# A change to a kernel

A Trainium2 kernel in raw Bass. Each change is traced through the code before it is run; then its result is given, and at the end why.

## The inputs

From the reference program:

~~~python
kernel_name = 'mk_seq_preln_d2_jaxref_r8_2521b6'
~~~

The reference program's inputs, by name, type and shape:

~~~text
L0_attn_x: float32 [2, 1024, 128]
L0_attn_w_qkv: float32 [384, 128]
L0_attn_w_proj: float32 [128, 128]
L0_attn_b_proj: float32 [128]
L0_attn_w_dwc: float32 [128, 3]
L0_attn_b_dwc: float32 [128]
L0_ffn_router_w: float32 [8, 128]
L0_ffn_w1: float32 [8, 128, 512]
L0_ffn_w2: float32 [8, 512, 128]
L1_attn_Wa: float32 [128, 128]
L1_attn_Wx: float32 [128, 128]
L1_attn_ba: float32 [128]
L1_attn_bx: float32 [128]
L1_attn_Lam: float32 [128]
L1_ffn_router_scale: float32 [128]
L1_ffn_router_w: float32 [128, 8]
L1_ffn_gating_w: float32 [8, 2, 256, 128]
L1_ffn_linear_w: float32 [8, 256, 128]
L1_ffn_per_expert_scale: float32 [8]
~~~

## The kernel

This version passes the check below. Parts that the changes do not touch are left out, as marked.

~~~python
import concourse.bass as bass
from concourse import mybir
from contextlib import ExitStack
BATCH, SEQ, CH = 2, 1024, 128
TOKENS = BATCH * SEQ
P = 128
TILES = TOKENS // P
TG = 4
GROUPS = TILES // TG
GT = TG * P
BT = TILES // BATCH
BG = GROUPS // BATCH
HEADS = 16
HD = CH // HEADS
FOCUS_EPS = 1e-6
LN_EPS = 1e-5
RMS_EPS = 1e-6
EXPERTS, TOP = 8, 2
HID0, HID1 = 512, 256
SLOT_TILES = TOKENS * TOP // P + EXPERTS - 1
PEEL, STEPS = 3, 6
ROUNDS = (SLOT_TILES - PEEL - 1) // STEPS
LAST = PEEL + ROUNDS * STEPS
EARLY = -((EXPERTS * (P - 1) - BT * P * TOP) // P)
assert PEEL + STEPS <= EARLY
SEGMENTS = 2 * EXPERTS
REG = TOKENS + P
DUMP = EXPERTS * REG
DUMP_TILES = SLOT_TILES - TOKENS * TOP // P + 1
XROWS = DUMP + DUMP_TILES * P
XW = CH + 2
NO_ROW = 1 << 20
# ... lines 33 to 39 stand in the diff
C_DWC, C_BDWC, C_BA, C_BX, C_LAM, C_RS, C_R0, C_R1, C_END = 0, 3, 4, 5, 6, 7, 8, 16, 24
def two_layers(nc, x, wqkv, wproj, cols, rows, wpack, wa, wx, out, upto=99):
    f32, f32r, i32, u32 = mybir.dt.float32, mybir.dt.float32r, mybir.dt.int32, mybir.dt.uint32
    ALU, ACT, AX = mybir.AluOpType, mybir.ActivationFunctionType, mybir.AxisListType
# ... lines 44 to 47 left out
    ys_d = [nc.dram_tensor(f"expert_out{l}", [TOP * TOKENS, CH], f32).ap() for l in range(2)]
    ctx = ExitStack()
    with ctx:
        def sb(name, shape, dt=f32):
            return ctx.enter_context(nc.sbuf_tensor(name, shape, dt))
        def sem(name):
            return ctx.enter_context(nc.semaphore(name))
        X = sb("X", [P, TILES, CH])
        XN = sb("XN", [P, TILES, CH])
        XNT = sb("XNT", [P, GROUPS, GT])
        BQ = sb("BQ", [P, 2, GROUPS, GT])
# ... lines 59 to 66 stand in the diff
        WP = sb("WP", [P, CH])
        WK = sb("WK", [P, 3, CH])
        WA = sb("WA", [P, CH])
        WX = sb("WX", [P, CH])
        COLS = sb("COLS", [P, C_END])
# ... lines 72 to 83 left out
        SBASE = sb("SBASE", [P, SEGMENTS + 1])
        ESTEP = sb("ESTEP", [P, SEGMENTS])
        SOFF = sb("SOFF", [P, 2, SEGMENTS + 1])
        SLEN = sb("SLEN", [P, 2, SEGMENTS])
        SEND = sb("SEND", [P, 2, SEGMENTS + 1])
        SROW = sb("SROW", [P, 2, SEGMENTS + 1])
        SDIF = sb("SDIF", [P, 2, SEGMENTS])
        JIDX = sb("JIDX", [P, SLOT_TILES])
# ... lines 92 to 96 left out
        EPSC = sb("EPSC", [P, 1])
        ST = sb("ST", [P, 4, TILES, 6])
        MV = sb("MV", [P, 4, TILES, 2])
        VE = sb("VE", [P, 5, TILES])
        RSTD = sb("RSTD", [P, 5, TILES])
        ALAM = sb("ALAM", [P, 1])
        RSC = sb("RSC", [P, EXPERTS])
        RMS = sb("RMS", [P, TILES])
        LG = sb("LG", [P, 2, TILES, EXPERTS])
        V8 = sb("V8", [P, 2, TILES, 8])
        I8 = sb("I8", [P, 2, TILES, 8], u32)
        IF = sb("IF", [P, 2, TILES, TOP])
        OH = sb("OH", [P, 2, TILES, TOP, EXPERTS])
        M = sb("M", [P, 2, BATCH, EXPERTS, BT])
        MC = sb("MC", [P, 2, BATCH, EXPERTS, BT])
        EX = sb("EX", [P, 2, TILES, 8])
        PR = sb("PR", [P, 2, TILES, 8])
        SP8 = sb("SP8", [P, 2, BT, EXPERTS])
        SPP = sb("SPP", [P, 2, BT, TOP, EXPERTS])
        SPS = sb("SPS", [P, 2, BT, TOP, EXPERTS])
        WARM = sb("WARM", [P, 2])
# ... lines 118 to 128 stand in the diff
        XH = [sb(f"XH{i}", [P, P], f32r) for i in range(3)]
        XL = [sb(f"XL{i}", [P, P], f32r) for i in range(3)]
        H = [xn[:, i * HID0:(i + 1) * HID0] for i in range(3)]
        G0 = [xnt[:, 512 + i * HID1:512 + (i + 1) * HID1] for i in range(3)]
        HH = [sb(f"HH{i}", [P, HID0], f32r) for i in range(3)]
        HL = [sb(f"HL{i}", [P, HID0], f32r) for i in range(3)]
        YS = [xnt[:, 1280 + i * CH:1280 + (i + 1) * CH] for i in range(3)]
        bank = [ctx.enter_context(nc.psum_tensor(f"bank{i}", [P, 512], f32)) for i in range(8)]
        Q, K = BQ[:, 0], BQ[:, 1]
        v_bank = [bank[3], bank[7]] * 2
# ... lines 139 to 146 stand in the diff
                at += low * UP_COLS
                return W[:, at:at + CHUNK]
            pairs = W[:, 2 * at:2 * (at + CHUNK)].rearrange("p (n two c) -> p n two c", two=2, c=CH)
            return pairs[:, :, low, :]
# ... lines 151 to 155 left out
        names = """x0 x1 x2 x3 wqkv wproj small wawx const dest wraw0 wraw1 whi wlo dumped out
          xnT_ps xnT q k v rq rk q2 k2 q3 k3 s3 r3 vr kv kvb
          num rden ot oT_ps o proj xb x1a bias_ps bias wk bd rsc alam
# ... lines 159 to 161 left out
        for n in """stats aggr ve rstd norm xs0 xs1 xs2 xt xh xl h1 gel h ht hh hl y ys yo0 yo1 yo2
              meta sent yrow ylo ysfree""".split():
            s[n] = sem("s_" + n)
        for l in range(2):
            for n in """nT_ps nT logit_ps lg exps ex sel rank_ps slot row copy scat0 scat1 rows padrow pads table
              mse rms sum
              yl0 yl1 yl2 yl3 res chain""".split():
# ... lines 169 to 177 left out
        def pipeline(engine, step):
# ... lines 179 to 183 left out
            for c in range(LAST, SLOT_TILES):
                step(c, None)
        def sp_ffn(sp, l):
            B, RB = l * SLOT_TILES, l * 16 * (SLOT_TILES // 3)
            sp.wait_ge(s[f"rows_{l}"], 1)
            sp.wait_ge(s[f"scat0_{l}"], 16 * BT * TOP)
# ... lines 190 to 201 left out
            sp.wait_ge(s[f"scat1_{l}"], 16 * BT * TOP)
# ... lines 203 to 208 left out
            for u in range(3):
                sp.wait_ge(s[f"yo{u}"], RB + 16 * (SLOT_TILES // 3))
# ... lines 211 to 217 left out
        def _(sp):
# ... lines 219 to 246 left out
            done = {1: "x1a", 2: "x1a", 3: "res_0", 4: "xc"}.get(upto, "res_1")
            for g in range(GROUPS):
                sp.wait_ge(s[done], g + 1)
                sp.dma_start(out_v[:, g * TG:(g + 1) * TG, :], X[:, g * TG:(g + 1) * TG, :]
                             ).then_inc(s["out"], 16)
            sp.wait_ge(s["out"], 16 * GROUPS)
        def pool_rstd(pool, l, g):
            sl = slice(g * TG, (g + 1) * TG)
            pool.wait_ge(s["ve"], l * GROUPS + g + 1)
# ... lines 256 to 285 left out
        def pool_sum(pool, l, g):
            pool.wait_ge(s[f"yl{g}_{l}"], 16 * TOP)
            nc.gpsimd.tensor_tensor(Q[:, g], Q[:, g], K[:, g], ALU.add).then_inc(s[f"sum_{l}"], 1)
        @block.gpsimd
        def _(pool):
            g_ = nc.gpsimd
# ... lines 292 to 303 left out
            const(g_.memset(PAD[:, :], 0.0))
            const(g_.affine_select(out=IDENT[:, :], in_=IDENT[:, :], compare_op=ALU.not_equal, fill=1.0,
                                   base=0, pattern=[[-1, P]], channel_multiplier=1), False)
            const(g_.affine_select(out=NLOWER[:, :], in_=NLOWER[:, :], compare_op=ALU.is_ge, fill=0.0,
                                   base=0, pattern=[[-1, P]], channel_multiplier=1), False)
            const(g_.memset(RESET[:, :, 0:1], 0.0), False)
            hm = HEADM[:, :].rearrange("p (h d) -> p h d", d=HD)
            const(g_.affine_select(out=hm, in_=hm, compare_op=ALU.is_ge, fill=0.0,
                                   base=0, pattern=[[-HD, HEADS], [0, HD]], channel_multiplier=1))
            const(g_.affine_select(out=hm, in_=hm, compare_op=ALU.is_ge, fill=0.0,
                                   base=HD - 1, pattern=[[HD, HEADS], [0, HD]], channel_multiplier=-1), False)
            const(g_.memset(PAD[:, CH:CH + 1], float(NO_ROW)), False)
            for b in range(BATCH):
                const(g_.memset(O[:, b, 0:1], 0.0), False)
                const(g_.memset(O[:, b, SEQ + 1:SEQ + 2], 0.0), False)
            const(g_.memset(EPSC[:, :], FOCUS_EPS), False)
            const(g_.iota(IOTA8[:, :], pattern=[[1, EXPERTS]], base=0, channel_multiplier=0,
                          allow_small_or_imprecise_dtypes=True), False)
            const(g_.iota(SBASE[:, 0:SEGMENTS].rearrange("p (a e) -> p a e", a=2),
                          pattern=[[0, 2], [REG, EXPERTS]], base=0, channel_multiplier=0,
                          allow_small_or_imprecise_dtypes=True), False)
            const(g_.memset(SBASE[:, SEGMENTS:], float(DUMP)), False)
            const(g_.memset(ESTEP[:, :], 1.0), False)
            const(g_.memset(SOFF[:, :, :], 0.0), False)
            const(g_.memset(SEND[:, :, 0:1], 0.0))
            const(g_.memset(ESTEP[:, EXPERTS - 1:EXPERTS], float(1 - EXPERTS)), False)
            const(g_.memset(ESTEP[:, SEGMENTS - 1:], 0.0), False)
            const(g_.iota(EBASE[:, :], pattern=[[REG, EXPERTS]], base=0, channel_multiplier=0,
                          allow_small_or_imprecise_dtypes=True), False)
            const(g_.iota(JIDX[:, :], pattern=[[1, SLOT_TILES]], base=0, channel_multiplier=0,
                          allow_small_or_imprecise_dtypes=True))
            assert c[0] == NC_TOTAL, c[0]
            for g in range(GROUPS):
                pool_rstd(pool, 0, g)
            wl = [0]
            def low(n, end=LOW_POOL):
                for _ in range(n):
                    k = wl[0]
                    if k >= end:
                        return
                    wl[0] += 1
                    pool.wait_ge(s["whi"], k + 1)
# ... lines 346 to 366 stand in the diff
                pool_rstd(pool, 1, 2)
                pool_rstd(pool, 1, 3)
                pool_scatter(pool, 0, 0, range(2, BT))
                pool_scatter(pool, 0, 1, range(BT))
            if upto >= 3:
                pool_ffn(pool, 0)
                if upto == 3:
                    for g in range(GROUPS):
                        pool_sum(pool, 0, g)
            if upto >= 4:
# ... lines 377 to 381 left out
                def gated_in(g):
                    pool.wait_ge(s["i"], g + 1)
                    g_.tensor_tensor(K[:, g], K[:, g], XNT[:, g], ALU.mult).then_inc(s["ix"], 1)
                gated_in(0)
                gated_in(1)
            if upto == 4:
                gated_in(2)
                gated_in(3)
            if upto >= 5:
# ... lines 391 to 403 left out
                for g in range(GROUPS):
                    pool_sum(pool, 1, g)
        def act_copy(act, dst, src, sm):
            nc.scalar.activation(dst, src, ACT.Copy).then_inc(s[sm], 1)
# ... lines 408 to 410 left out
        def act_second(act, l, b):
            sl = slice(b * BT, (b + 1) * BT)
            act.wait_ge(s["norm"], (2 * l + 1) * TILES + BT * (b + 1))
# ... lines 414 to 418 left out
        def act_ffn(act, l):
# ... lines 420 to 431 left out
            def high(c, i):
                act.wait_ge(s["ht"], tile(c, i) + (B + 1))
                act_copy(act, HH[c % 3][:, 0:F], bank[4 + c % 2][:, 0:F], "hh")
# ... lines 435 to 439 left out
            def step(c, i):
                if c + 1 < SLOT_TILES:
# ... lines 442 to 445 left out
                if c >= 1:
                    high(c - 1, i)
            first(0, None)
            pipeline(act, step)
            weigh_low(SLOT_TILES - 3, None)
            high(SLOT_TILES - 1, None)
            weigh_low(SLOT_TILES - 2, None)
            weigh_low(SLOT_TILES - 1, None)
        @block.scalar
        def _(act):
            a_ = nc.scalar
# ... lines 457 to 462 left out
            def high(n, end=CHUNKS0):
                for _ in range(n):
                    k = wh[0]
                    if k >= end:
                        return
                    wh[0] += 1
                    act.wait_ge(s[f"wraw{k % 2}"], 16 * (k // 2 + 1))
                    act_copy(act, part(k, 0), chunk(k), "whi")
            act.wait_ge(s["bias_ps"], 1)
            act_copy(act, BIAS[:, :], bank[7][:, 0:CH + EXPERTS], "bias")
            def turned(g):
                act.wait_ge(s["xnT_ps"], g + 1)
                act_copy(act, XNT[:, g], bank[g % 2][:, :], "xnT")
# ... lines 476 to 516 stand in the diff
                high(CHUNKS0)
                act_second(act, 0, 1)
                act_exps(act, 0, 1)
                a_.activation(WARM[:, 0:1], EPSC[:, :], ACT.Gelu)
            if upto >= 3:
                act_ffn(act, 0)
            if upto >= 4:
                act.wait_ge(s["y"], SLOT_TILES)
                high(2, CHUNKS)
                act.wait_ge(s["small"], 32)
                a_.activation(ALAM[:, :], COLS[:, C_LAM:C_LAM + 1], ACT.Sigmoid).then_inc(s["alam"], 1)
                def turned_in(g):
                    act.wait_ge(s["t3_ps"], g + 1)
                    act_copy(act, XNT[:, g], bank[g % 2][:, :], "t3")
                def gates(g):
                    act.wait_ge(s["res_0"], g + 1)
                    act.wait_ge(s["r_ps"], g + 1)
                    a_.activation(Q[:, g], bank[2 + g % 2][:, :], ACT.Sigmoid,
                                  bias=COLS[:, C_BA:C_BA + 1]).then_inc(s["r"], 1)
                    act.wait_ge(s["i_ps"], g + 1)
                    a_.activation(K[:, g], bank[4 + g % 2][:, :], ACT.Sigmoid,
                                  bias=COLS[:, C_BX:C_BX + 1]).then_inc(s["i"], 1)
                def decay(groups):
                    for g in groups:
                        act.wait_ge(s["r"], g + 1)
                        a_.activation(Q[:, g], Q[:, g], ACT.Exp, scale=-float(np.log(8.0))).then_inc(s["e"], 1)
                def scale_in(groups):
                    for g in groups:
                        act.wait_ge(s["t2"], g + 1)
                        a_.activation(XN[:, g * TG:(g + 1) * TG], XN[:, g * TG:(g + 1) * TG],
                                      ACT.Sqrt, scale=-1.0, bias=ONES[:, 0:1]).then_inc(s["sq"], 1)
# ... lines 548 to 575 left out
        def transposes(pe, dst, src, g, ln, sm_out):
            for t in range(TG):
                if ln is not None:
                    pe.wait_ge(s["norm"], ln * TILES + g * TG + t + 1)
                last = nc.tensor.transpose(dst[:, t * P:(t + 1) * P], src(t), IDENT[:, :])
            last.then_inc(s[sm_out], 1)
        def pe_turn(pe, l, g):
            if l == 1 and g >= 2:
                pe.wait_ge(s["nT_1"], g - 1)
            transposes(pe, turn_bank[l][g], lambda t: PB[:, 0, g * TG + t, 0:CH], g, 2 * l + 1, f"nT_ps_{l}")
        def pe_logits(pe, l, b):
            if l == 1:
                pe.wait_ge(s["rsc"], 1)
            rw = COLS[:, C_R0:C_R0 + EXPERTS] if l == 0 else RSC[:, :]
            for g in range(b * BG, (b + 1) * BG):
                pe.wait_ge(s[f"nT_{l}"], g + 1)
                for t in range(TG):
                    at = ((g % BG) * TG + t) * EXPERTS
                    last = nc.tensor.matmul(logit_bank[l][b][:, at:at + EXPERTS], XNT[:, g, t * P:(t + 1) * P],
                                            rw, start=True, stop=True)
            last.then_inc(s[f"logit_ps_{l}"], 1)
        def pe_rank(pe, l, b):
            pe.wait_ge(s[f"sel_{l}"], b + 1)
            o = rank_bank[l][b][:, 0:BT * EXPERTS].rearrange("p (t e) -> p t e", e=EXPERTS)
            nc.tensor.matmul(o, NLOWER[:, :], M[:, l, b].rearrange("p e t -> p t e"), start=True, stop=False)
            nc.tensor.matmul(o, ONES[:, :], MC[:, l, b].rearrange("p e t -> p t e"), start=False, stop=(b == 0))
            n = rank_bank[l][b][:, BT * EXPERTS:(BT + 1) * EXPERTS]
            before = MC[:, l, 0, :, BT - 1]
            if b == 1:
                nc.tensor.matmul(o, ONES[:, :], before.unsqueeze(1).to_broadcast([P, BT, EXPERTS]),
                                 start=False, stop=True)
            last = nc.tensor.matmul(n, ONES[:, :], before, start=True, stop=(b == 0))
            if b == 1:
                last = nc.tensor.matmul(n, ONES[:, :], MC[:, l, 1, :, BT - 1], start=False, stop=True)
            last.then_inc(s[f"rank_ps_{l}"], 1)
        def pe_ffn(pe, l):
# ... lines 612 to 657 left out
            def step(c, i):
                if c + 1 < SLOT_TILES:
                    xpose(c + 1, i)
                else:
                    pe.wait_ge(s["xl"], B + SLOT_TILES)
# ... lines 663 to 667 left out
                if c + 1 < SLOT_TILES:
# ... lines 669 to 673 left out
            hxpose(SLOT_TILES - 1, None)
            down(SLOT_TILES - 2, None)
            down(SLOT_TILES - 1, None)
        @block.tensor
        def _(pe):
# ... lines 679 to 687 left out
            def turn(g):
                if g >= 2:
                    pe.wait_ge(s["xnT"], g - 1)
                transposes(pe, bank[g % 2], lambda t: XN[:, g * TG + t, :], g, 0, "xnT_ps")
            def project(g):
                if g == 0:
                    pe.wait_ge(s["wqkv"], 16)
                    pe.wait_ge(s["bias"], 1)
# ... lines 696 to 701 stand in the diff
                last.then_inc(s["k"], 1)
                if g >= 1:
                    pe.wait_ge(s["rq"], g)
                mm(bank[4][:, :], WQKV[:, 0:CH], XNT[:, g], start=True, stop=True).then_inc(s["q"], 1)
                if g >= 2:
                    pe.wait_ge(s["vr"], g - 1)
                for t in range(TG):
                    last = mm(v_bank[g][:, t * P:(t + 1) * P], XNT[:, g, t * P:(t + 1) * P],
                              WQKV[:, 2 * CH:3 * CH], start=True, stop=True)
                last.then_inc(s["v"], 1)
            def kv_sum(g):
                pe.wait_ge(s["k3"], g + 1)
                pe.wait_ge(s["vr"], g + 1)
                if g == 2:
                    pe.wait_ge(s["kvb"], 2)
                for t in range(TG):
                    last = mm(bank[5][:, 0:CH + HEADS], K[:, g, t * P:(t + 1) * P], VR[:, g % 2, t, :],
                              start=(g % 2 == 0 and t == 0), stop=(g % 2 == 1 and t == TG - 1))
                last.then_inc(s["kv"], 1)
# ... lines 721 to 731 stand in the diff
                    last = mm(den_bank[g][:, t * HEADS:(t + 1) * HEADS], q_t, KSB[:, g // 2], start=True, stop=True)
# ... lines 733 to 742 stand in the diff
                pe.wait_ge(s["xnT"], GROUPS)
                if g >= 2:
                    pe.wait_ge(s["x1a"], g - 1)
                    if upto >= 2:
                        pe.wait_ge(s["nT_0"], g - 1)
                b, first = g // 2, (g % 2) * GT
                for t in range(TG):
                    for k in range(3):
                        at = first + t * P + k
                        last = mm(bank[g % 2][:, t * P:(t + 1) * P], O[:, b, at:at + P], WK[:, k, :],
                                  start=(k == 0), stop=(k == 2))
                last.then_inc(s["proj"], 1)
# ... lines 755 to 786 stand in the diff
                pe_turn(pe, 0, 3)
                pe_logits(pe, 0, 1)
                pe_rank(pe, 0, 1)
            if upto >= 3:
                pe_ffn(pe, 0)
            if upto >= 4:
                pe.wait_ge(s["wawx"], 32)
                def turned_in(g):
                    if g >= 2:
                        pe.wait_ge(s["t3"], g - 1)
                    transposes(pe, bank[g % 2], lambda t: XN[:, g * TG + t, :], g, 2, "t3_ps")
                def gate_products(g):
# ... lines 799 to 801 left out
                    mm(bank[2 + g % 2][:, :], WA[:, :], XNT[:, g], start=True, stop=True).then_inc(s["r_ps"], 1)
                    mm(bank[4 + g % 2][:, :], WX[:, :], XNT[:, g], start=True, stop=True).then_inc(s["i_ps"], 1)
                def scanned(g):
# ... lines 805 to 807 left out
                    b, first = g // 2, 1 + (g % 2) * GT
                    transposes(pe, bank[6 + g % 2], lambda t: O[:, b, first + t * P:first + (t + 1) * P], g,
# ... lines 810 to 816 left out
                pe.wait_ge(s["ys"], SLOT_TILES)
# ... lines 818 to 821 left out
                pe.wait_ge(s["r"], GROUPS)
                pe.wait_ge(s["i"], GROUPS)
                if upto >= 5:
                    pe_turn(pe, 1, 0)
                    pe_turn(pe, 1, 1)
                    pe_logits(pe, 1, 0)
# ... lines 828 to 836 left out
        def ln_stats(v, l, g, src):
            for t in range(g * TG, (g + 1) * TG):
                nc.vector.bn_stats(ST[:, l, t], src(t)).then_inc(s["stats"], 1)
            for t in range(g * TG, (g + 1) * TG):
                v.wait_ge(s["stats"], l * TILES + t + 1)
                nc.vector.bn_aggr(MV[:, l, t], ST[:, l, t]).then_inc(s["aggr"], 1)
            v.wait_ge(s["aggr"], l * TILES + TG * (g + 1))
            sl = slice(g * TG, (g + 1) * TG)
            nc.vector.tensor_scalar_add(VE[:, l, sl], MV[:, l, sl, 1], LN_EPS).then_inc(s["ve"], 1)
        def ln_norm(v, l, g, src, dst):
            v.wait_ge(s["rstd"], l * GROUPS + g + 1)
            for t in range(g * TG, (g + 1) * TG):
                nc.vector.tensor_scalar(dst(t), src(t), MV[:, l, t, 0:1], RSTD[:, l, t:t + 1],
                                        ALU.subtract, ALU.mult).then_inc(s["norm"], 1)
        def dve_mse(v, b):
            sl = slice(b * BT, (b + 1) * BT)
            v.wait_ge(s["rstd"], 3 * GROUPS + BG * (b + 1))
            ve = VE[:, 4, sl]
            nc.vector.tensor_tensor(ve, MV[:, 3, sl, 1], RSTD[:, 3, sl], ALU.mult).then_inc(s["msq"], 1)
            v.wait_ge(s["msq"], 2 * b + 1)
            nc.vector.tensor_tensor(ve, ve, RSTD[:, 3, sl], ALU.mult).then_inc(s["msq"], 1)
            v.wait_ge(s["msq"], 2 * b + 2)
            nc.vector.tensor_scalar_add(ve, ve, RMS_EPS).then_inc(s["mse_1"], 1)
        def dve_route(v, l, b, chain):
            V = nc.vector
            sl = slice(b * BT, (b + 1) * BT)
            def link(ins):
                chain[0] += 1
                ins.then_inc(s[f"chain_{l}"], 1)
                v.wait_ge(s[f"chain_{l}"], chain[0])
            def plain(ins):
                chain[0] += 1
                ins.then_inc(s[f"chain_{l}"], 1)
            logit = logit_bank[l][b][:, 0:BT * EXPERTS].rearrange("p (t e) -> p t e", e=EXPERTS)
            v.wait_ge(s[f"logit_ps_{l}"], b + 1)
            V.tensor_copy(LG[:, l, sl], logit).then_inc(s[f"lg_{l}"], 1)
            v.wait_ge(s[f"lg_{l}"], b + 1)
            for t in range(b * BT, (b + 1) * BT):
                plain(V.max(V8[:, l, t], LG[:, l, t]))
            v.wait_ge(s[f"chain_{l}"], chain[0])
            for t in range(b * BT, (b + 1) * BT):
                plain(V.max_index(I8[:, l, t], V8[:, l, t], LG[:, l, t]))
            v.wait_ge(s[f"chain_{l}"], chain[0])
            link(V.tensor_copy(IF[:, l, sl], I8[:, l, sl, 0:TOP]))
            full = [P, BT, TOP, EXPERTS]
            link(V.tensor_tensor(OH[:, l, sl], IOTA8[:, :].unsqueeze(1).unsqueeze(1).to_broadcast(full),
                                 IF[:, l, sl].unsqueeze(3).to_broadcast(full), ALU.is_equal))
            link(V.tensor_tensor(M[:, l, b].rearrange("p e t -> p t e"), OH[:, l, sl, 0], OH[:, l, sl, 1], ALU.add))
            flat = "p e t -> p (e t)"
            V.tensor_tensor_scan(MC[:, l, b].rearrange(flat), RESET[:, :, :].rearrange(flat),
                                 M[:, l, b].rearrange(flat), 0.0, ALU.mult, ALU.add
                                 ).then_inc(s[f"sel_{l}"], 1)
            less = V.tensor_tensor(EX[:, l, sl], V8[:, l, sl], V8[:, l, sl, 0:1].to_broadcast([P, BT, 8]),
                                   ALU.subtract)
            if l == 0:
                less.then_inc(s["exps_0"], 1)
            else:
                plain(less)
                v.wait_ge(s["rms_1"], b + 1)
                link(V.tensor_scalar_mul(RMS[:, sl], RSTD[:, 4, sl], float(np.float32(CH) ** np.float32(-0.5))))
                V.tensor_tensor(EX[:, l, sl], EX[:, l, sl], RMS[:, sl].unsqueeze(2).to_broadcast([P, BT, 8]),
                                ALU.mult).then_inc(s["exps_1"], 1)
        def dve_slots(v, l, b, chain):
            V = nc.vector
            sl = slice(b * BT, (b + 1) * BT)
            def link(ins):
                chain[0] += 1
                ins.then_inc(s[f"chain_{l}"], 1)
                v.wait_ge(s[f"chain_{l}"], chain[0])
            v.wait_ge(s[f"rank_ps_{l}"], b + 1)
            rank = rank_bank[l][b][:, 0:BT * EXPERTS].rearrange("p (t e) -> p t e", e=EXPERTS)
            sp8, spp = SP8[:, b], SPP[:, b]
            full = [P, BT, TOP, EXPERTS]
            link(V.tensor_tensor(sp8, rank, EBASE[:, :].unsqueeze(1).to_broadcast([P, BT, EXPERTS]), ALU.add))
            link(V.tensor_tensor(spp, sp8.unsqueeze(2).to_broadcast(full), OH[:, l, sl], ALU.mult))
            with nc.allow_low_precision(reason="whole numbers below 2**24: exact"):
                V.tensor_reduce(SL[:, l, sl], spp, AX.X, ALU.add).then_inc(s[f"slot_{l}"], 1)
        def dve_weights(v, l, b, chain):
            V = nc.vector
            sl = slice(b * BT, (b + 1) * BT)
            def link(ins):
                chain[0] += 1
                ins.then_inc(s[f"chain_{l}"], 1)
                v.wait_ge(s[f"chain_{l}"], chain[0])
            full = [P, BT, TOP, EXPERTS]
            v.wait_ge(s[f"ex_{l}"], b + 1)
            pr = PR[:, l, sl]
            two = [P, BT, TOP]
            link(V.tensor_reduce(pr[:, :, 0:1], EX[:, l, sl], AX.X, ALU.add))
            link(V.reciprocal(pr[:, :, 1:2], pr[:, :, 0:1]))
            prob = pr[:, :, 2:4]
            link(V.tensor_tensor(prob, EX[:, l, sl, 0:TOP], pr[:, :, 1:2].to_broadcast(two), ALU.mult))
            link(V.tensor_tensor(pr[:, :, 4:5], prob[:, :, 0:1], prob[:, :, 1:2], ALU.add))
            if l == 1:
                link(V.tensor_scalar(pr[:, :, 6:7], pr[:, :, 4:5], 0.0, None, ALU.is_gt))
                link(V.tensor_tensor(pr[:, :, 4:5], pr[:, :, 4:5], pr[:, :, 6:7], ALU.mult))
                link(V.tensor_scalar(pr[:, :, 6:7], pr[:, :, 6:7], -1.0, 1.0, ALU.mult, ALU.add))
                link(V.tensor_tensor(pr[:, :, 4:5], pr[:, :, 4:5], pr[:, :, 6:7], ALU.add))
            link(V.reciprocal(pr[:, :, 5:6], pr[:, :, 4:5]))
            wt = PB[:, :, sl, CH + 1:CH + 2].rearrange("p k t a -> p t (k a)")
            if l == 0:
                V.tensor_tensor(wt, prob, pr[:, :, 5:6].to_broadcast(two), ALU.mult).then_inc(s["row_0"], 1)
            else:
                link(V.tensor_tensor(prob, prob, pr[:, :, 5:6].to_broadcast(two), ALU.mult))
                spp = SPS[:, b]
                link(V.tensor_tensor(spp, OH[:, l, sl],
                                     BIAS[:, CH:].unsqueeze(1).unsqueeze(1).to_broadcast(full), ALU.mult))
                link(V.tensor_reduce(pr[:, :, 6:8], spp, AX.X, ALU.add))
                V.tensor_tensor(wt, prob, pr[:, :, 6:8], ALU.mult).then_inc(s["row_1"], 1)
        def dve_early(v, l, chain):
            V = nc.vector
            def link(ins):
                chain[0] += 1
                ins.then_inc(s[f"chain_{l}"], 1)
                v.wait_ge(s[f"chain_{l}"], chain[0])
# ... lines 952 to 956 left out
        def dve_table(v, l, chain, weights_between):
            V = nc.vector
            def link(ins):
                chain[0] += 1
                ins.then_inc(s[f"chain_{l}"], 1)
                v.wait_ge(s[f"chain_{l}"], chain[0])
            v.wait_ge(s[f"rank_ps_{l}"], BATCH)
            n = rank_bank[l][1][:, BT * EXPERTS:(BT + 1) * EXPERTS]
            V.tensor_tensor(CNTI[:, l, 0], n, EBASE[:, :], ALU.add).then_inc(s[f"padrow_{l}"], 1)
# ... lines 966 to 987 left out
        def dve_ffn(v, l):
# ... lines 989 to 997 left out
            def weigh(c, i):
                v.wait_ge(s["ylo"], tile(c, i) + (B + 1))
                V.scalar_tensor_tensor(YS[c % 3][:, :], bank[6 + c % 2][:, 0:CH], META[:, l, column(c, i), 1],
                                       YS[c % 3][:, :], ALU.mult, ALU.add).then_inc(s["ys"], 1)
                V.tensor_copy(YROW[c % 3][:, :], META[:, l, column(c, i), 0]).then_inc(s["yrow"], 1)
            def gate(c, i):
                v.wait_ge(s["gel"], tile(c, i) + (B + 1))
                V.tensor_tensor(H[c % 3][:, 0:F], bank[1 + c % 3][:, F:2 * F], G0[c % 3][:, :], ALU.mult
# ... lines 1006 to 1010 left out
            def step(c, i):
                if c + 1 < SLOT_TILES:
# ... lines 1013 to 1021 left out
            weigh(SLOT_TILES - 3, None)
            hlow(SLOT_TILES - 1, None)
            weigh(SLOT_TILES - 2, None)
            weigh(SLOT_TILES - 1, None)
        def dve_residual(v, l, g):
            v.wait_ge(s[f"sum_{l}"], g + 1)
            sl = slice(g * TG, (g + 1) * TG)
            nc.vector.tensor_tensor(X[:, sl], X[:, sl], Q[:, g].rearrange("p (t c) -> p t c", t=TG), ALU.add
                                    ).then_inc(s[f"res_{l}"], 1)
        @block.vector
        def _(v):
            V = nc.vector
            xrow = lambda t: X[:, t, :]
            v.wait_ge(s["small"], 32)
            v.wait_ge(s["const"], NC_TOTAL)
# ... lines 1037 to 1049 stand in the diff
                v.wait_ge(s["s3"], g + 1)
                if g >= 2:
                    v.wait_ge(s["kv"], g - 1)
                V.reciprocal(VR[:, g % 2, :, CH:], S3[:, g % 2]).then_inc(s["r3"], 1)
                v.wait_ge(s["r3"], g + 1)
                v.wait_ge(s["v"], g + 1)
                full = [P, TG, HEADS, HD]
                V.tensor_tensor(VR[:, g % 2, :, 0:CH].rearrange("p t (h d) -> p t h d", d=HD),
                                v_bank[g][:, :].rearrange("p (t h d) -> p t h d", t=TG, d=HD),
                                VR[:, g % 2, :, CH:].unsqueeze(3).to_broadcast(full), ALU.mult).then_inc(s["vr"], 1)
            def kv_block(b):
                v.wait_ge(s["kv"], 2 * b + 2)
                V.tensor_tensor(KV[:, b], bank[5][:, 0:CH], HEADM[:, :], ALU.mult).then_inc(s["kvb"], 1)
                V.scalar_tensor_tensor(KSB[:, b], bank[5][:, CH:CH + HEADS], FOCUS_EPS, HEADM[:, 0:P:HD],
                                       ALU.add, ALU.mult).then_inc(s["kvb"], 1)
            def attended(g):
                v.wait_ge(s["num"], g + 1)
                V.reciprocal(RD[:, g % 2], den_bank[g][:, 0:TG * HEADS].rearrange(
                    "p (t h) -> p t h", t=TG)).then_inc(s["rden"], 1)
                v.wait_ge(s["rden"], g + 1)
                if g >= 2:
                    v.wait_ge(s["oT_ps"], g - 1)
                V.tensor_tensor(OTM[:, g % 2].rearrange("p t (h d) -> p t h d", d=HD),
                                num_bank[g][:, :].rearrange("p (t h d) -> p t h d", t=TG, d=HD),
                                RD[:, g % 2].unsqueeze(3).to_broadcast([P, TG, HEADS, HD]), ALU.mult
                                ).then_inc(s["ot"], 1)
            def projected(g):
                v.wait_ge(s["proj"], g + 1)
                v.wait_ge(s["xb"], g + 1)
                V.tensor_tensor(X[:, g * TG:(g + 1) * TG, :],
                                bank[g % 2][:, :].rearrange("p (t c) -> p t c", t=TG),
                                X[:, g * TG:(g + 1) * TG, :], ALU.add).then_inc(s["x1a"], 1)
            def stats(g):
                v.wait_ge(s[f"x{g}"], 16)
                ln_stats(v, 0, g, xrow)
            def norm(g):
                ln_norm(v, 0, g, xrow, lambda t: XN[:, t, :])
# ... lines 1087 to 1110 stand in the diff
            def stats_in(l, g, done, n):
                v.wait_ge(s[done], n)
                ln_stats(v, l, g, xrow)
            def low(first, end):
                for k in range(first, end):
                    v.wait_ge(s["whi"], k + 1)
                    v.wait_ge(s["wlo"], k)
# ... lines 1118 to 1123 stand in the diff
                projected(3)
            if upto >= 2:
# ... lines 1126 to 1138 stand in the diff
                stats_in(1, 2, "x1a", 3)
                stats_in(1, 3, "x1a", 4)
                ln_norm(v, 1, 2, xrow, pbrow)
                ln_norm(v, 1, 3, xrow, pbrow)
                low(LOW_POOL, LOW_POOL + 2)
                dve_route(v, 0, 1, chain)
                dve_weights(v, 0, 1, chain)
                dve_slots(v, 0, 1, chain)
                dve_table(v, 0, chain, lambda: low(LOW_POOL + 2, CHUNKS0))
            if upto >= 3:
                dve_ffn(v, 0)
                if upto == 3:
                    for g in range(GROUPS):
                        dve_residual(v, 0, g)
            if upto >= 4:
                v.wait_ge(s["y"], SLOT_TILES)
                low(CHUNKS0, CHUNKS0 + 2)
                def norm3(g):
                    ln_norm(v, 2, g, xrow, lambda t: XN[:, t, :])
# ... lines 1158 to 1163 left out
                def carried(g):
                    v.wait_ge(s["alam"], 1)
                    v.wait_ge(s["e"], g + 1)
                    V.tensor_scalar_mul(Q[:, g], Q[:, g], ALAM[:, :]).then_inc(s["at"], 1)
                    v.wait_ge(s["at"], g + 1)
                    at = Q[:, g].rearrange("p (t c) -> p t c", t=TG)
                    V.tensor_tensor(XN[:, g * TG:(g + 1) * TG], at, at, ALU.mult).then_inc(s["t2"], 1)
                def recurrence(g):
                    v.wait_ge(s["sq"], g + 1)
                    v.wait_ge(s["ix"], g + 1)
                    V.tensor_tensor(K[:, g], K[:, g], XN[:, g * TG:(g + 1) * TG].rearrange("p t c -> p (t c)"),
                                    ALU.mult).then_inc(s["bt"], 1)
# ... lines 1176 to 1180 left out
                    V.tensor_tensor_scan(O[:, b, first:first + GT], Q[:, g], K[:, g],
                                         0.0 if g % 2 == 0 else O[:, b, first - 1:first],
                                         ALU.mult, ALU.add).then_inc(s["yscan"], 1)
                def added(g):
                    v.wait_ge(s["yT"], g + 1)
                    V.tensor_tensor(X[:, g * TG:(g + 1) * TG, :],
                                    bank[6 + g % 2][:, :].rearrange("p (t c) -> p t c", t=TG),
                                    X[:, g * TG:(g + 1) * TG, :], ALU.add).then_inc(s["xc"], 1)
# ... lines 1189 to 1200 left out
            if upto >= 5:
                chain = [0]
# ... lines 1203 to 1263 left out
~~~

## The check

Each version is built for the chip and then run in the instruction-level simulator with its race detector on. The run must end, and the outputs must be finite and agree with the reference within bounds. A version can fail by a data race, a semaphore race, a deadlock, NaN or inf, wrong values, a read of memory that it has not written, or a refusal by the build. The simulator fills memory that was never written with NaN and refuses most reads of bytes that still belong to an earlier tile. The race detector takes semaphore waits and drains, with what follows from them, as order. Queue order serves between TensorE's matmuls and transposes, except in the row-tile case below; on another engine it does not order a compute instruction's write after an earlier compute instruction's read, whatever the distance. It also counts as data races, when nothing orders them, two engines on one PSUM bank and 32-partition quadrant, reads included; two matmuls from different row tiles of one tiling mode into one bank and quadrant; and two Pool instructions in which different Q7 cores both read or both write the same 16 partitions, the cores being counted from each operand's start partition. A wait on an engine's compute instruction covers its earlier compute instructions. Most reads of SBUF or PSUM bytes last written under another tensor's name are refused, padding included.

## Change 1, to the kernel above

~~~diff
--- before.py
+++ after.py
@@ -33,7 +33,7 @@
 CHUNK = 1024
 WCOLS = EXPERTS * (HID0 + HID0 + 2 * HID1 + HID1)
 CHUNKS = WCOLS // CHUNK
-LOW_POOL = 5
+LOW_POOL = 4
 CHUNKS0 = EXPERTS * 2 * HID0 // CHUNK
 WRES = EXPERTS * 2 * HID0
 UP_COLS = EXPERTS * 512
@@ -59,8 +59,6 @@
         O = sb("O", [P, BATCH, SEQ + 2])
         PBF = sb("PBF", [P, TOP * TILES * XW])
         PB = PBF[:, :].rearrange("p (k t c) -> p k t c", k=TOP, t=TILES)
-        SQ = PBF[:, 0:4 * GT].rearrange("p (a b n) -> p a b n", a=2, b=2)
-        OTM = PBF[:, 4 * GT:6 * GT].rearrange("p (b t c) -> p b t c", b=2, t=TG)
         W = sb("W", [P, 2 * WRES], f32r)
         RAW = sb("RAW", [P, 2, CHUNK])
         WQKV = sb("WQKV", [P, 3 * CH])
@@ -118,11 +116,15 @@
         SL = sb("SL", [P, 2, TILES, TOP], i32)
         CNT = sb("CNT", [P, 2, 4, EXPERTS])
         CNTI = sb("CNTI", [P, 2, 3, EXPERTS], i32)
-        TE = sb("TE", [P, 2, SLOT_TILES * SEGMENTS])
+        TEF = sb("TEF", [P, 2 * SLOT_TILES * SEGMENTS])
+        TE = TEF[:, :].rearrange("p (a n) -> p a n", a=2)
+        OTM = TEF[:, 0:2 * GT].rearrange("p (b t c) -> p b t c", b=2, t=TG)
         TR = sb("TR", [P, 3, SLOT_TILES])
         TBL = sb("TBL", [P, 2, 2, SLOT_TILES], i32)
         xnt = XNT[:, :, :].rearrange("p g n -> p (g n)")
         xn = XN[:, :, :].rearrange("p t c -> p (t c)")
+        SQK = [XN[:, 0:TG], XNT[:, 0], XN[:, 0:TG], XN[:, 2 * TG:3 * TG]]
+        SQQ = [XN[:, TG:2 * TG], XNT[:, 1], XN[:, TG:2 * TG], XN[:, 3 * TG:]]
         XS = [xnt[:, i * XW:(i + 1) * XW] for i in range(3)]
         META = sb("META", [P, 2, SLOT_TILES, 2])
         YROW = [sb(f"YROW{i}", [P, 1], i32) for i in range(3)]
@@ -139,8 +141,8 @@
         num_bank = [bank[6], bank[4]] * 2
         den_bank = [bank[2], bank[1], bank[2], bank[5]]
         turn_bank = [[bank[0], bank[1], bank[3], bank[7]], [bank[0], bank[1]] * 2]
-        logit_bank = [[bank[6], bank[2]], [bank[2], bank[3]]]
-        rank_bank = [[bank[4], bank[5]], [bank[4], bank[5]]]
+        logit_bank = [[bank[3], bank[2]], [bank[2], bank[3]]]
+        rank_bank = [[bank[7], bank[5]], [bank[4], bank[5]]]
         def part(c, low):
             at = (c if c < CHUNKS0 else c - CHUNKS0) * CHUNK
             if at < UP_COLS:
@@ -346,21 +348,21 @@
                     g_.tensor_tensor(part(k, 1), chunk(k), part(k, 0).bitcast(f32), ALU.subtract
                                      ).then_inc(s["wlo"], 1)
             pool.wait_ge(s["bias"], 1)
+            g_.iota(PB[:, :, :, CH:CH + 1].rearrange("p k t a -> p k (t a)"),
+                    pattern=[[TOKENS, TOP], [P, TILES]], base=0, channel_multiplier=1,
+                    allow_small_or_imprecise_dtypes=True).then_inc(s["dest"], 1)
             for g in range(GROUPS):
                 pool.wait_ge(s["norm"], TG * (g + 1))
                 g_.tensor_tensor(X[:, g * TG:(g + 1) * TG, :], X[:, g * TG:(g + 1) * TG, :],
                                  BIAS[:, 0:CH].unsqueeze(1).to_broadcast([P, TG, CH]), ALU.add
                                  ).then_inc(s["xb"], 1)
-                low(1)
+                if g >= 1:
+                    low(1)
             if upto < 2:
                 low(CHUNKS0)
             if upto >= 2:
                 pool_rstd(pool, 1, 0)
                 pool_rstd(pool, 1, 1)
-                pool.wait_ge(s["o"], GROUPS)
-                g_.iota(PB[:, :, :, CH:CH + 1].rearrange("p k t a -> p k (t a)"),
-                        pattern=[[TOKENS, TOP], [P, TILES]], base=0, channel_multiplier=1,
-                        allow_small_or_imprecise_dtypes=True).then_inc(s["dest"], 1)
                 low(1)
                 pool.wait_ge(s["dest"], 1)
                 pool_scatter(pool, 0, 0, range(0, 2))
@@ -476,41 +478,46 @@
             def squares(g):
                 act.wait_ge(s["k"], g + 1)
                 a_.activation(K[:, g], bank[2][:, :], ACT.Relu).then_inc(s["rk"], 1)
-                act.wait_ge(s["rk"], g + 1)
-                if g >= 2:
-                    act.wait_ge(s["k3"], g - 1)
-                a_.activation(SQ[:, 1, g % 2], K[:, g], ACT.Square, bias=EPSC[:, :]).then_inc(s["k2"], 1)
                 act.wait_ge(s["q"], g + 1)
                 a_.activation(Q[:, g], bank[4][:, :], ACT.Relu).then_inc(s["rq"], 1)
-                act.wait_ge(s["rq"], g + 1)
-                if g >= 2:
-                    act.wait_ge(s["q3"], g - 1)
-                a_.activation(SQ[:, 0, g % 2], Q[:, g], ACT.Square, bias=EPSC[:, :]).then_inc(s["q2"], 1)
+                if g == 1:
+                    act.wait_ge(s["v"], 2)
+                if g == 2:
+                    act.wait_ge(s["q3"], 1)
+                for src, dst, ready, done in ((K, SQK, "rk", "k2"), (Q, SQQ, "rq", "q2")):
+                    act.wait_ge(s[ready], g + 1)
+                    x = src[:, g] if g == 1 else src[:, g].rearrange("p (t c) -> p t c", t=TG)
+                    a_.activation(dst[g], x, ACT.Square, bias=EPSC[:, :]).then_inc(s[done], 1)
             def attention_out(g):
                 act.wait_ge(s["oT_ps"], g + 1)
-                act_copy(act, O[:, g // 2, 1 + (g % 2) * GT:1 + (g % 2 + 1) * GT], v_bank[g][:, :],
+                act_copy(act, O[:, g // 2, 1 + (g % 2) * GT:1 + (g % 2 + 1) * GT], num_bank[g][:, :],
                          "o")
             turned(0)
-            for g in range(GROUPS):
-                if g + 1 < GROUPS:
-                    turned(g + 1)
-                squares(g)
-                if g < 2:
-                    high(1)
+            turned(1)
+            squares(0)
+            squares(1)
+            turned(2)
             high(1)
+            squares(2)
+            high(1)
+            turned(3)
             attention_out(0)
             attention_out(1)
             high(1)
-            attention_out(2)
-            high(1)
-            attention_out(3)
+            squares(3)
+            if upto < 2:
+                attention_out(2)
+                attention_out(3)
             if upto < 2:
                 high(CHUNKS0)
             if upto >= 2:
                 act_turned(act, 0, 0)
                 act_turned(act, 0, 1)
                 act_second(act, 0, 0)
+                high(1)
                 act_exps(act, 0, 0)
+                attention_out(2)
+                attention_out(3)
                 high(2)
                 act_turned(act, 0, 2)
                 act_turned(act, 0, 3)
@@ -696,6 +703,9 @@
                 pe.wait_ge(s["xnT"], g + 1)
                 if g >= 1:
                     pe.wait_ge(s["rk"], g)
+                if g == 3:
+                    pe.wait_ge(s["rden"], 1)
+                    pe.wait_ge(s["o"], 2)
                 for t in range(TG):
                     last = mm(bank[2][:, t * P:(t + 1) * P], XNT[:, g, t * P:(t + 1) * P],
                               WQKV[:, CH:2 * CH], start=True, stop=True)
@@ -721,11 +731,10 @@
             def attend(g):
                 pe.wait_ge(s["kvb"], 2 * (g // 2 + 1))
                 pe.wait_ge(s["q3"], g + 1)
-                pe.wait_ge(s["rk"], GROUPS)
-                pe.wait_ge(s["rq"], GROUPS)
-                pe.wait_ge(s["xnT"], GROUPS)
+                pe.wait_ge(s["rk"], 3 if g < 2 else 4)
+                pe.wait_ge(s["rq"], 3 if g < 2 else 4)
                 if g >= 2:
-                    pe.wait_ge(s["ot"], g - 1)
+                    pe.wait_ge(s["o"], g - 1)
                 for t in range(TG):
                     q_t = Q[:, g, t * P:(t + 1) * P]
                     mm(num_bank[g][:, t * P:(t + 1) * P], q_t, KV[:, g // 2], start=True, stop=True)
@@ -733,10 +742,7 @@
                 last.then_inc(s["num"], 1)
             def turn_out(g):
                 pe.wait_ge(s["ot"], g + 1)
-                pe.wait_ge(s["vr"], GROUPS - 1 + g % 2)
-                if g >= 2:
-                    pe.wait_ge(s["o"], g - 1)
-                transposes(pe, v_bank[g], lambda t: OTM[:, g % 2, t, :], g, None, "oT_ps")
+                transposes(pe, num_bank[g], lambda t: OTM[:, g % 2, t, :], g, None, "oT_ps")
             def output(g):
                 pe.wait_ge(s["o"], 2 * (g // 2) + 2)
                 pe.wait_ge(s["wk"], 3)
@@ -755,32 +761,33 @@
             turn(0)
             turn(1)
             project(0)
-            turn(2)
             project(1)
             kv_sum(0)
-            turn(3)
+            turn(2)
+            kv_sum(1)
             project(2)
-            kv_sum(1)
-            project(3)
             attend(0)
             attend(1)
-            kv_sum(2)
             turn_out(0)
             turn_out(1)
-            kv_sum(3)
+            pe.wait_ge(s["rden"], 2)
+            turn(3)
             output(0)
             output(1)
+            project(3)
+            kv_sum(2)
+            if upto >= 2:
+                pe_turn(pe, 0, 0)
+                pe_turn(pe, 0, 1)
+                pe_logits(pe, 0, 0)
+            kv_sum(3)
+            if upto >= 2:
+                pe_rank(pe, 0, 0)
             attend(2)
             attend(3)
             turn_out(2)
             turn_out(3)
-            if upto >= 2:
-                pe_turn(pe, 0, 0)
-                pe_turn(pe, 0, 1)
-                pe_logits(pe, 0, 0)
             output(2)
-            if upto >= 2:
-                pe_rank(pe, 0, 0)
             output(3)
             if upto >= 2:
                 pe_turn(pe, 0, 2)
@@ -1037,13 +1044,13 @@
             V.tensor_scalar_mul(BD[:, :], ONES[:, :], COLS[:, C_BDWC:C_BDWC + 1]).then_inc(s["bd"], 1)
             V.tensor_scalar_mul(RSC[:, :], COLS[:, C_R1:C_R1 + EXPERTS], COLS[:, C_RS:C_RS + 1]
                                 ).then_inc(s["rsc"], 1)
-            def cube(src, g, i, ready, done):
+            def cube(src, g, squares, ready, done):
                 v.wait_ge(s[ready], g + 1)
-                V.scalar_tensor_tensor(src[:, g], src[:, g], FOCUS_EPS, SQ[:, i, g % 2], ALU.add, ALU.mult
-                                       ).then_inc(s[done], 1)
+                x = src[:, g] if g == 1 else src[:, g].rearrange("p (t c) -> p t c", t=TG)
+                V.scalar_tensor_tensor(x, x, FOCUS_EPS, squares[g], ALU.add, ALU.mult).then_inc(s[done], 1)
             def features(g):
-                cube(K, g, 1, "k2", "k3")
-                cube(Q, g, 0, "q2", "q3")
+                cube(K, g, SQK, "k2", "k3")
+                cube(Q, g, SQQ, "q2", "q3")
                 v.wait_ge(s["k3"], g + 1)
                 V.tensor_reduce(S3[:, g % 2], K[:, g].rearrange("p (t h d) -> p t h d", t=TG, d=HD), AX.X, ALU.add
                                 ).then_inc(s["s3"], 1)
@@ -1087,24 +1094,22 @@
             stats(0)
             stats(1)
             norm(0)
+            norm(1)
             stats(2)
-            norm(1)
+            norm(2)
+            features(0)
+            features(1)
+            kv_block(0)
+            stats(3)
+            norm(3)
             v.wait_ge(s["wproj"], 16)
             V.tensor_scalar_mul(WK[:, 0], WP[:, :], COLS[:, 0:1]).then_inc(s["wk"], 1)
             V.tensor_scalar_mul(WK[:, 2], WP[:, :], COLS[:, 2:3]).then_inc(s["wk"], 1)
             V.scalar_tensor_tensor(WK[:, 1], WP[:, :], COLS[:, 1:2], WP[:, :], ALU.mult, ALU.add
                                    ).then_inc(s["wk"], 1)
-            norm(2)
-            features(0)
-            stats(3)
-            norm(3)
-            features(1)
-            features(2)
-            kv_block(0)
             attended(0)
             attended(1)
-            features(3)
-            kv_block(1)
+            features(2)
             projected(0)
             projected(1)
             pbrow = lambda t: PB[:, 0, t, 0:CH]
@@ -1118,6 +1123,8 @@
                     V.tensor_tensor(part(k, 1), chunk(k), part(k, 0).bitcast(f32), ALU.subtract
                                     ).then_inc(s["wlo"], 1)
             if upto < 2:
+                features(3)
+                kv_block(1)
                 attended(2)
                 attended(3)
                 projected(2)
@@ -1126,13 +1133,15 @@
                 chain = [0]
                 stats_in(1, 0, "x1a", 1)
                 stats_in(1, 1, "x1a", 2)
+                ln_norm(v, 1, 0, xrow, pbrow)
+                ln_norm(v, 1, 1, xrow, pbrow)
+                features(3)
+                dve_route(v, 0, 0, chain)
+                kv_block(1)
+                dve_weights(v, 0, 0, chain)
+                dve_slots(v, 0, 0, chain)
                 attended(2)
                 attended(3)
-                ln_norm(v, 1, 0, xrow, pbrow)
-                ln_norm(v, 1, 1, xrow, pbrow)
-                dve_route(v, 0, 0, chain)
-                dve_weights(v, 0, 0, chain)
-                dve_slots(v, 0, 0, chain)
                 projected(2)
                 projected(3)
                 dve_early(v, 0, chain)
~~~

### Trace

1. Hunks in order.
 - `LOW_POOL` 5→4: splits the low-part chunks between Pool and Vector.
 - `SQ`, `OTM` leave `PBF`.
 - `TEF` replaces `TE`; `OTM` aliases `TEF`; `SQK`/`SQQ` alias `XN` and `XNT`.
 - `logit_bank[0][0]` 6→3, `rank_bank[0][0]` 4→7.
 - Pool: the iota into `PB` moves ahead of the `xb` loop and loses its `o` wait; `low(1)` is skipped at g=0.
 - ACT: `squares` is rewritten, `attention_out` reads `num_bank`, and the order changes.
 - PE: `project(3)` gains waits, `attend`/`turn_out` waits change, and the order changes.
 - DVE: `cube` is rewritten and the order changes.

2. Space and names. `TE` held 2·SLOT_TILES·16 floats with SLOT_TILES = 32+7 = 39, so 1248; `TEF` is the same size. `OTM` needs 2·512 = 1024 ≤ 1248, so it fits. `SQ`/`OTM` were views of `PBF`, so no bytes move. `OTM` and `TE` share the tensor `TEF`, so names agree. `SQK[0]=XN[:,0:4]` is [P,4,128], and `src` is rearranged to match; `XNT[:,1]` is [P,512], and for g==1 `src[:,g]` is flat. Shapes agree.

3. Pool low chunks. CHUNKS0 = 8·1024/1024 = 8. Pool does `low(1)` at g=1,2,3 (k=0,1,2), then one more (k=3): 4 = LOW_POOL. Vector does 4,5 then 6,7, each with `wait_ge(s["wlo"], k)`. ACT `high`: chunk k into RAW[k%2] arrives on `wraw`; high calls before `act_turned` are three (k=0,1,2), then one after `act_second` (k=3), then `high(2)`, then `high(CHUNKS0)`.
 Does Pool deadlock? k=2 needs `whi`≥3, the third high, which follows `attention_out(1)`. That needs `oT_ps`≥2, and nothing there needs `xb`≥4. The RAW refill of chunk 2 needs low 0, done at Pool g=1 after `norm`≥8. Chunk 3's high needs `act_second(0,0)`, which needs `norm` ≥ 16+8 = 24, from ln_norm layer 1 groups 0 and 1, which need `rstd`≥6 from `pool_rstd(1,0)`/`(1,1)`. Those run after the Pool loop and before the last `low(1)`. No cycle.

4. `norm` count. Vector issues norm(0..3), TILES=16 increments, then 1,0 and 1,1 up to 24. Pool waits 4,8,12,16, all from norms before `attended`. `rstd` order on Pool is 0..3, then 1,0 and 1,1, matching `ve` order.

5. Iota into `PB` column CH: earlier `SQ`/`OTM` shared `PBF`, hence the `o` wait. Now who else touches `PBF` early? `ln_norm` writes columns 0:CH, weights write CH+1; both are disjoint from column CH. Pool `low`/`dest` waits remain before `pool_scatter`. Closed.

6. ACT order against PE and DVE. PE: turn0, turn1, project0, project1, kv_sum0, turn2, kv_sum1, project2. ACT: turned0, turned1, squares0, squares1, turned2, high, squares2, high, turned3, attention_out0,1, high, squares3.
 - project(1) needs `rk`≥1 and `rq`≥1, both issued in squares(0) before its Square. squares(0): waits k≥1, Relu, q≥1, Relu, then Squares into `XN[:,0:4]` and `XN[:,4:8]`.
 - Does `XN[:,0:4]` still have a reader? turn(0) read it on PE; `k`≥1 comes from project(0), after turn(0) and turn(1) on PE, and a wait covers earlier PE instructions. Vector's norm(0), norm(1) wrote it, and PE waited `norm`; the order follows through. Closed for XN groups 0 and 1.
 - squares(1) writes `XNT[:,0]` and `XNT[:,1]` after `v`≥2, i.e. project(1) done, which read XNT 0 and 1. Closed by `act.wait_ge(s["v"], 2)`.
 - squares(2) reuses `XN[:,0:4]` and `[:,4:8]`: `q3`≥1 covers cube K(0) and Q(0), the readers, earlier on DVE. Closed.
 - squares(3) writes `XN[:,8:12]`, `XN[:,12:]`: turn(2) and turn(3) read them, and `k`≥4 from project(3) follows both on PE. Closed.

7. `XNT[:,0]`, `XNT[:,1]` next writers: `act_turned(0,0)` copies nT into XNT. Readers of the squares are cube K(1), Q(1) on DVE. `act_turned` must wait `nT_ps_0`, and PE `pe_turn(0,0)` waits `norm` for ln 1 (≥17), issued by DVE after features(1). Covered.
 Then `XNT[:,2]`: project(2) reads it and pe logits use group 0,1 only until later; project(3) precedes pe_turn on PE.

8. PSUM banks. turn uses bank[g%2]; project uses 2 (k), 4 (q), v_bank 3/7; kv_sum uses 5; num_bank 6,4,6,4; den_bank 2,1,2,5; turn_out now lands in num_bank 6,4; output uses bank[g%2]; pe_turn(0,·) uses 0,1,3,7; logit 3 then 2; rank 7 then 5.
 - turn(2) into bank0 waits `xnT`≥1; turn(3) into bank1 waits `xnT`≥2, plus `rden`≥2 because attend(1) used bank1 as den. Reader of den bank1 is Vector's reciprocal. Closed.
 - attend(1) writes bank1: earlier reader turned(1), `xnT`≥2; `rk`≥3 comes from ACT after turned(2). Closed.
 - attend(0) writes bank6 (fresh) and den bank2: k(2) Relu read, `rk`≥3. attend(1) writes bank4: `rq`≥3. Closed.

9. turn_out(0) writes bank6 after `ot`≥1, when the OTM multiply has read num. turn_out(1) likewise bank4, `ot`≥2. `attention_out` reads them by ACT after `oT_ps`. project(3) writes bank2 after `rk`≥3 and `rden`≥1, and bank4 after `rq`≥3 and `o`≥2 (the latter stated before k). v_bank[3]=bank7 after `vr`≥2. Closed.

10. output(0) writes bank0: waits `o`≥2, `xnT`≥4. `xnT`=4 is turned(3), before `attention_out(0)` on ACT. Needs turn(3) on PE, which stands before output(0). turn(3) needs `norm`≥16 and `rden`≥2. Vector order: features0, features1, kv_block0, stats3, norm3, wk, attended0, attended1, features2. features(2) comes after attended(0,1), but attend(0) needs `q3`≥1 and attend(1) `q3`≥2: features(0), features(1). Fine. kv_block(0) needs `kv`≥2, kv_sum(1), which needs `k3`≥2 and `vr`≥2. Fine. O halo for output(0) and (1): group 1's tail element reads O at index 1024+1 region; at = 512+384+2, up to 1026, wait: batch b holds SEQ+2, boundaries are memset. Fine.

11. ACT turned(3) stands after squares(2). squares(2) needs `k`≥3 and `q`≥3 from project(2); project(2) needs `xnT`≥3 (turned(2), before). project(2) on bank2 needs `rk`≥2, v_bank bank3 needs `vr`≥1. kv_sum(1) precedes it. Fine. The `high(1)` before squares(2) is chunk 0 and after it chunk 1, fed without low (two RAW slots). Chunk 2's high needs low 0 by Pool: at Pool g=1, `whi`≥1. Fine.

12. The last printed-order hazard: output(0)/(1) read O, then projected(0),(1) read banks 0,1 on DVE after `features(2)`. features(2) reads squares(2), issued before turned(3). features(2) waits `v`≥3, s3; VR[:,0] is overwritten after `kv`≥1. Good. S3[:,0] is overwritten by features(2)'s reduce: its earlier reader is the reciprocal of g=0, whose `r3`≥1 was waited. Good.

13. Bank5: kv_sum(2) waits `kvb`≥2 and starts anew. kv_sum(2) needs `k3`≥3 and `vr`≥3. kv_sum(3) needs features(3), which DVE runs after ln_norm(1,0),(1,1). PE between: pe_turn 0 and 1, logits(0). pe_turn(0,0) writes bank0: prior reader projected(0), `x1a`; `norm`≥17 comes after stats_in's waits `x1a`. Closed. squares(3) on ACT precedes `act_turned`, and needs project(3) only, so PE's pe_turn does not block it.
 features(3) waits `v`≥4; fine. dve_route(0,0) waits `logit_ps_0`≥1: pe_logits(0,0), before kv_sum(3). Good.

14. logit bank 3: pe_logits(0,0) writes bank3. v_bank[2]=bank3, whose reader is features(2)'s `vr`; PE waited `vr`≥3 in kv_sum(2), before logits. Closed. rank bank 7: v_bank[3]=bank7's reader is `vr`≥4, waited in kv_sum(3) before pe_rank. Closed. pe_rank needs `sel_0`≥1 from dve_route, while kv_block(1) needs `kv`≥4 from kv_sum(3), earlier on PE. No cycle.

15. Then pe_turn(0,2) and (0,3) use bank3 and bank7. Bank3's reader is the `lg_0` copy; pe_turn(0,2) waits `norm`≥25 from ln_norm(1,2), after it on DVE. Bank7's readers, the rank add in dve_slots(0,0) and then dve_early, are also earlier on DVE. Closed.

16. attend(2): `kvb`≥4, `q3`≥3, `rk`≥4, `rq`≥4, `o`≥1. Num bank6: reader attention_out(0), `o`≥1. Den bank2: k(3) Relu read, `rk`≥4; prior den reader `rden`≥1. attend(3): bank4 with q(3), `rq`≥4, `o`≥2; den bank5: kv_block(1) reader, `kvb`≥4. `q3`≥4. Closed. OTM[:,0] rewritten after `oT_ps`≥1. Later bank2 as logit(0,1): reader `rden`≥3, implied by `ot`≥3. Bank5 as rank: `ot`≥4.
 ACT: attention_out(2),(3) come after act_exps(0,0), which waits `exps_0`, from dve_route(0,0), not on attended. Pool's `o` wait is gone. output(2) waits `o`≥4 and, for upto≥2, `nT_0`≥1, and output(3) `nT_0`≥2: act_turned(0,0),(0,1) come before. `x1a`≥1 too. Closed.

17. Does `TEF` conflict? `dve_table` writes `TE` on Vector after attended(3); PE's turn_out(3) reads OTM. dve_early, and dve_table after it, come after projected(3), which waits `proj`≥4, from output(3), after turn_out(3) on PE. Closed, whichever part of `TE` is written.

18. XN/XNT as FFN or layer-norm buffers: `H` views `xn` and `G0`, `XS`, `YS` view `xnt`; the last square readers are cube(3) on DVE. PE's first FFN work follows kv_sum(3) (`k3`≥4), though `q3`≥4 arrives by attend(3). Loads on SP wait `rows_0`, `scat0_0`, later still. For `XNT[:,2]`, `[:,3]`, `act_turned(0,2)` follows pe_turn(0,2) after project(3). Closed. XN slots for norm(2), norm(3) (8:12, 12:16) are written before project(3). VE/ACT Square into `XN[:,4:8]` at g=0 follows `k`≥1 after turn(1). Closed.

19. Pool `xb` adds to X while stats/norm read X: it waits `norm`, so stats and norm for that group are done. ACT table grouping affects speed only. `act_second(0,0)` waits `norm`≥24; its effect is in left-out lines. It is unchanged and paired with b=0; its body cannot be judged.

20. Weighing. No wait in the printed lines forms a cycle, and every re-used buffer has an ordering wait. The riskiest new access is the overlay of `SQK[1]`/`SQQ[1]` on `XNT`, closed by `act.wait_ge(s["v"], 2)`; next is `logit_bank[0][0]` on bank 3, closed by `vr`≥3 in `kv_sum(2)`. Residual risk sits in left-out lines that touch `TE`, `act_second` and `act_exps`. The forecast is a pass.

Verdict before the run: it passes the check (chance of passing: 77 in 100).

### Result

The version passed the check.

## Why change 1 passed

A near version deadlocked:

~~~text
DeadlockException: Deadlock detected!
simulate(): machine quiescent with 53 timeline(s) still parked — deadlock:
  core 0 I-1235: parked on SemWait { wait: SyncWait { sync_type: semaphore, id: 197, ant_name: Some("s_slot_0"), wait_mode: sem_ge_imm, wait_value: Some(2), wait_reg: None }, receive_overhead_ns: 8 }
  core 0 I-1786: parked on SemWait { wait: SyncWait { sync_type: semaphore, id: 110, ant_name: Some("s_wraw0"), wait_mode: sem_ge_imm, wait_value: Some(64), wait_reg: None }, receive_overhead_ns: 8 }
[cut]
~~~

From that version to this one:

~~~diff
--- before.py
+++ after.py
@@ -34,5 +34,5 @@
 WCOLS = EXPERTS * (HID0 + HID0 + 2 * HID1 + HID1)
 CHUNKS = WCOLS // CHUNK
-LOW_POOL = 5
+LOW_POOL = 4
 CHUNKS0 = EXPERTS * 2 * HID0 // CHUNK
 WRES = EXPERTS * 2 * HID0
@@ -519,5 +519,5 @@
                 attention_out(2)
                 attention_out(3)
-                high(3)
+                high(2)
                 act_turned(act, 0, 2)
                 act_turned(act, 0, 3)
~~~

The easiest place to break is the split of the low parts between Pool and Vector. `if g >= 1: low(1)` runs three times and the later `low(1)` once, so Pool makes chunks 0 to 3. Vector begins at `low(LOW_POOL, LOW_POOL + 2)`, and each of its chunks waits `v.wait_ge(s["wlo"], k)`. `LOW_POOL = 4` makes the two ends meet.

The near version kept 5. No printed Pool call then makes chunk 4, so `wlo` stops at 4. Vector starts at chunk 5 and waits for 5, ahead of `dve_route(v, 0, 1, chain)` and `dve_slots(v, 0, 1, chain)`. That explains `s_slot_0` parked at 2; the waiter is likely Pool's scatter of batch 1, `pool_scatter(pool, 0, 1, range(BT))`.

On ACT, `high(3)` after chunk 3 takes chunks 4, 5 and 6, and chunk 6 waits for 16·(6//2+1) = 64 on `wraw0`, the other parked wait. Its load likely needs the raw slot of chunk 4 released; those lines are left out. `high(2)` moves that wait behind `act_turned(act, 0, 3)`, but by itself it would not supply chunk 4 (not run). The rule, that each chunk needs one maker, comes from the code.

On a chip. No chip run of this version is shown, and a pass in the simulator leaves that open.

The trace in hindsight. The forecast was right. Step 3 decides it: "4 = LOW_POOL" is the count that the near version broke. It follows the chain only to chunk 3; chunks 4 to 7 close the same way, as Vector makes 4 and 5 before `dve_route(v, 0, 1, chain)`, then 6 and 7. One detail of step 6 is wrong: `project(1)` reads only group 1 of `XNT`; group 0 was read by `project(0)`, earlier on PE, so the wait for `v`≥2 still covers both. Step 20 names the `XNT` overlay and bank 3 as the riskiest, not this count, though both are closed by the waits quoted. Step 16 on `act_exps`, step 17 on `dve_early` and step 19 on `act_second` rest partly on left-out bodies, as does the raw-slot refill in steps 3 and 11. The pass settles those doubts for the simulator.

To carry over. When a change removes or gates a call that does one unit of work shared between two engines, recount the calls on the first engine against the constant at which the second starts, and follow the in-order wait across that boundary.
